# A change to a kernel

A Trainium2 kernel in raw Bass. Each change is traced through the code before it is run; then its result is given, and at the end why.

## The inputs

The reference program's inputs, by name, type and shape:

~~~text
x: float32 [64, 64, 256]
ctx_2048: float32 [64, 64, 256]
mask_1xSxS2_ff0: float32 [1, 64, 64]
L0_attn_W_in: float32 [256, 1288]
L0_attn_conv_w: float32 [768, 4]
L0_attn_conv_b: float32 [768]
L0_attn_dt_bias: float32 [8]
L0_attn_A_log: float32 [8]
L0_attn_D_param: float32 [8]
L0_attn_norm_w: float32 [512]
L0_attn_W_out: float32 [512, 256]
L0_xattn_Wq: float32 [256, 2048]
L0_xattn_bq: float32 [2048]
L0_xattn_Wk: float32 [256, 512]
L0_xattn_bk: float32 [512]
L0_xattn_Wv: float32 [256, 512]
L0_xattn_bv: float32 [512]
L0_xattn_Wo: float32 [2048, 256]
L0_xattn_qn_w: float32 [128]
L0_xattn_kn_w: float32 [128]
L0_ffn_w_gate: float32 [1024, 256]
L0_ffn_w_up: float32 [1024, 256]
L0_ffn_w_down: float32 [256, 1024]
L0_ffn_ln_weight: float32 [1024]
~~~

## The kernel

This version passes the check below. Parts that the changes do not touch are left out, as marked.

~~~python
from contextlib import ExitStack
import numpy as np
import concourse.bass as bass
from concourse import mybir
F32 = mybir.dt.float32
BF16 = mybir.dt.bfloat16
F32R = mybir.dt.float32r
ACT = mybir.ActivationFunctionType
ALU = mybir.AluOpType
AX = mybir.AxisListType
P = 128
SEQ = 64
# ... lines 13 to 36 left out
def after(eng, step, tiles):
    if not isinstance(tiles, int) or tiles > 0:
        eng.wait_ge(step.sem, tiles * step.rate - (step.rate - step.k - 1))
# ... lines 40 to 44 left out
def decoder_layer(nc, x, ctx_2048, mask, W_in, conv_w, conv_b, dt_bias, A_log, D_param, norm_w, W_out,
# ... lines 46 to 51 left out
    with ExitStack() as ctx:
# ... lines 53 to 141 left out
        o_lo = sb("o_lo", [P, NH, 2, SEQ], F32R)
        o_f = [ksq[:].rearrange("p a b -> p (a b)").rearrange("p (h l) -> p h l", h=8),
               th[:, 0:XCH, :].rearrange("p a b -> p (a b)").rearrange("p (h l) -> p h l", h=8)]
        wo_stage = stage[:, 1, :].rearrange("p (h n) -> p h n", h=NH // 2)
        wk = pT[:].rearrange("p j n -> p (j n)").rearrange("p (c n) -> p c n", c=DC)
        x_f = sb("x_f", [P, D])
        x3 = sb("x3", [P, D])
        f_st = sb("f_st", [P, 6])
        f_mv = sb("f_mv", [P, 4])
        f_xn = sb("f_xn", [P, D])
        f_qb = sb("f_qb", [P, D], BF16)
        f_qT = sb("f_qT", [P, DC, P], BF16)
        f_sc = sb("f_sc", [P, 20])
        f_c = sb("f_c", [P, 3])
        hh = sb("hh", [P, 2 * FF])
        h, hl = hh[:, 0:FF], hh[:, FF:2 * FF]
        h_sq = pr[:].rearrange("p j a e -> p (j a e)")
        wv = h_sq.rearrange("p (c n) -> p c n", c=DC)
        round_c = sb("round_c", [P, 1])
        w_stage = [qT[:].rearrange("p a h s -> p (a h s)"), stage[:, 0, :], hh[:]]
        w_abs = q2[:].rearrange("p a h s -> p (a h s)")
        h_q = sb("h_q", [P, 2 * FF], BF16)
        w_tern = [h_q[:]] * 3
        h_qb = h_q[:, 0:FF]
        h_qT = h_q[:, FF:2 * FF].rearrange("p (c n) -> p c n", c=FC)
        bank = [ctx.enter_context(nc.psum_tensor(f"bank{n}", [P, 512], F32)) for n in range(8)]
        M0, M1, M2, X0, X1, X2, F0, F1 = bank
        names = """p_waited v_waited g_waited sp_waited a_waited x_loaded c_loaded out_stored
          w_bc_l w_in_l w_conv w_rate w_bq w_qk w_skip w_out_l w_small w_q_l w_attn w_o_l w_kv w_gate_l w_up_l w_down_l
          c_memset c_ident c_select c_later c_consts c_round p_exp p_scaled p_wout p_qk p_hi p_lo p_ohi p_olo
          q_sum q_tot q_mean q_step q_bf q_t q_evac
          xm_loaded m_stats+m_mean m_veps+m_rstd m_xn m_T m_xnT m_X2+m_Z+m_X1 m_tapb+m_tapa
          m_raw+m_rl+m_nabs m_u m_up+m_rec+m_ratio m_log m_dt+m_dtA m_dAh+m_dAl m_Rh+m_Rl m_seg m_E m_tz m_zs
          m_tap m_convb+m_conva m_tb+m_ta m_bc+m_xs m_G m_Gm+m_Ma m_Xtr m_Xdt m_xd
          m_Y m_y+m_yf m_sq m_ssy m_v4+m_ry m_out m_x1
          x_hold x_copy x_stats+x_mean x_veps+x_rstd x_xn x_T x_TT x_K+x_V x_kb+x_vb x_ksq x_kv+x_rk+x_kh
# ... lines 178 to 184 stand in the diff
        s = {}
        for group in names:
            parts = group.split("+")
            shared = sem(group.replace("+", "_"))
            for k, part in enumerate(parts):
                s[part] = Step(shared, len(parts), k)
        x_Q = [s["x_Q0"], s["x_Q1"], s["x_Q2"], s["x_Q3"]]
        x_qb = [s["x_qb0"], s["x_qb1"], s["x_qb2"], s["x_qb3"]]
        x_q2 = [s["x_sq0"], s["x_sq1"], s["x_sq2"], s["x_sq3"]]
        x_S, x_s1, x_s2 = [s["x_S0"], s["x_S1"]], [s["x_scaled0"], s["x_scaled1"]], [s["x_masked0"], s["x_masked1"]]
        x_mx, x_s4, x_ex = [s["x_mx0"], s["x_mx1"]], [s["x_less0"], s["x_less1"]], [s["x_ex0"], s["x_ex1"]]
        x_sum, x_inv, x_p = [s["x_sum0"], s["x_sum1"]], [s["x_inv0"], s["x_inv1"]], [s["x_p0"], s["x_p1"]]
        x_PT, x_pT = [s["x_PT0"], s["x_PT1"]], [s["x_pT0"], s["x_pT1"]]
        x_O = [s["x_O0"], s["x_O1"]]
        x_oh = [[s["x_oh00"], s["x_oh01"]], [s["x_oh10"], s["x_oh11"]]]
        x_of = [s["x_of00"], s["x_of11"]]
        x_ol = [[s["x_ol00"], s["x_ol01"]], [s["x_ol10"], s["x_ol11"]]]
        x_PTbank = [X1, F1]
        x_Obank = [[X2, X1], [X0, F1]]
        x_Qbank = [X0, X1, X2, X0]
        m_mixed = [M0[:, 0:2 * P], M2[:, 2 * P:4 * P]]
        W_CONV, W_RATE, W_SKIP, W_QK, W_SMALL, W_ATTN = 2, 2, 3, 2, 3, 2
        block = ctx.enter_context(nc.Block())
        def tiles(i):
            return [i + 2 - k if 0 <= i + 2 - k < TILES else None for k in range(7)]
        @block.sync
        def _(sp):
            def row(v, n):
                return v.rearrange("(o n) -> o n", o=1).to_broadcast([P, n])
            sp.dma_start(x_in[:], x_t[0]).then_inc(s["x_loaded"].sem, 16)
            w_cols = W_in.rearrange("(c p) n -> p c n", p=P)
            sp.dma_start(w_in[:, :, 2 * DI:], w_cols[:, :, 2 * DI:]).then_inc(s["w_bc_l"].sem, 16)
            sp.dma_start(w_in[:, :, 0:2 * DI], w_cols[:, :, 0:2 * DI]).then_inc(s["w_in_l"].sem, 16)
            def load_x(t):
                after(sp, s["m_xn"], t)
                sp.sem_inc(s["sp_waited"].sem, 1)
# ... lines 221 to 261 left out
            for n, (w, cols) in enumerate(((w_gate, D), (w_up, D))):
                sp.dma_start(w_stage[n].rearrange("p (j n) -> p j n", n=cols), w.rearrange("(j p) n -> p j n", p=P)
# ... lines 264 to 293 left out
        def _(pool):
# ... lines 295 to 322 left out
            def m_norm(t):
                inv_sqrt(t, s["m_mean"], s["m_veps"], s["m_rstd"], m_mv, LN_EPS)
# ... lines 325 to 373 left out
            def x_khat(t):
                ready(s["x_ksq"], t + 1)
                g.tensor_scalar(kss[:, 1, :], kss[:, 0, :], 1.0 / HD, RMS_EPS, ALU.mult, ALU.add).then_inc(s["x_kv"].sem, 1)
                after(pool, s["x_kv"], t + 1)
                g.tensor_tensor(kss[:, 2, :], kss[:, 1, :], minus_half[:, 0:NKV], ALU.pow).then_inc(s["x_rk"].sem, 1)
                after(pool, s["x_rk"], t + 1)
                g.tensor_tensor(kb[:], kb[:], bcast(kss[:, 2, :].unsqueeze(2), [P, NKV, HD]),
                                ALU.mult).then_inc(s["x_kh"].sem, 1)
# ... lines 382 to 402 left out
            def x_o_low(t, n):
                after(pool, x_of[n], t + 1)
                heads = slice(8 * n, 8 * n + 8)
                g.tensor_tensor(o_lo[:, heads, n, :], o_f[n], o_hi[:, heads, n, :].bitcast(F32),
                                ALU.subtract).then_inc(x_ol[n][n].sem, 1)
            def w_o_low(n):
                pool.wait_ge(s["p_ohi"].sem, n + 1)
                heads = slice(8 * n, 8 * n + 8)
# ... lines 411 to 421 left out
            def f_rms(t):
                after(pool, s["f_c"], t + 1)
                after(pool, s["f_ss"], t + 1)
                g.tensor_tensor(f_sc[:, 8:9], f_sc[:, 7:8], f_sc[:, 7:8], ALU.mult).then_inc(s["f_cc"].sem, 1)
                after(pool, s["f_cc"], t + 1)
                g.tensor_tensor(f_sc[:, 9:10], f_sc[:, 8:9], f_sc[:, 4:5], ALU.mult).then_inc(s["f_css"].sem, 1)
                ready(s["f_css"], t + 1)
                g.tensor_scalar(f_sc[:, 10:11], f_sc[:, 9:10], 1.0 / FF, RMS_EPS, ALU.mult, ALU.add).then_inc(s["f_var"].sem, 1)
                after(pool, s["f_var"], t + 1)
                g.tensor_tensor(f_sc[:, 11:12], f_sc[:, 10:11], minus_half[:, 0:1], ALU.pow).then_inc(s["f_rr"].sem, 1)
                after(pool, s["f_rr"], t + 1)
                g.tensor_tensor(f_sc[:, 12:13], f_sc[:, 11:12], f_sc[:, 7:8], ALU.mult).then_inc(s["f_crr"].sem, 1)
            def body(ms, mn, m, xa, xb, f, fb, first=None):
                if xb is not None:
                    x_mask(xb, 0)
                    x_mask(xb, 1)
                if f is not None:
                    f_norm(f)
                if xb is not None:
                    x_sub(xb, 0)
                    x_sub(xb, 1)
                if m is not None:
                    m_decay_in(m)
                if xb is not None:
                    x_prob(xb, 0)
                    x_prob(xb, 1)
                if first == 1:
                    x_split(xa)
                    pool.wait_ge(s["w_qk"].sem, 16 * W_QK)
                    g.tensor_tensor(qk_w[:, 2:3], qk_w[:, 0:1], qk_w[:, 1:2], ALU.mult).then_inc(s["p_qk"].sem, 1)
                    pool.wait_ge(s["p_qk"].sem, 1)
                    g.tensor_scalar(qk_w[:, 2:3], qk_w[:, 2:3], float(HD) ** -0.5, None, ALU.mult).then_inc(s["p_qk"].sem, 1)
                    pool.wait_ge(s["p_hi"].sem, 1)
                    g.tensor_tensor(wk_lo[:], wk, wk_hi[:].bitcast(F32), ALU.subtract).then_inc(s["p_lo"].sem, 1)
                    pool.wait_ge(s["p_hi"].sem, 2)
# ... lines 457 to 462 stand in the diff
                    w_o_low(0)
                if first == 2:
                    w_o_low(1)
# ... lines 466 to 481 stand in the diff
                    g.tensor_scalar(a_neg[:], a_neg[:], -1.0, None, ALU.mult).then_inc(s["p_scaled"].sem, 1)
                    pool.wait_ge(s["p_scaled"].sem, 3)
# ... lines 484 to 493 stand in the diff
                    x_norm(m)
                if mn is not None:
                    m_dt_log(mn)
            m_norm(0)
            pool.wait_ge(s["w_conv"].sem, 16 * W_CONV)
            g.tensor_scalar(cw[:], cw[:], 0.5, None, ALU.mult).then_inc(s["p_scaled"].sem, 1)
            g.tensor_scalar(cb[:], cb[:], 0.5, None, ALU.mult).then_inc(s["p_scaled"].sem, 1)
            body(*tiles(-1), first=-1)
            body(*tiles(0), first=0)
            body(*tiles(1), first=1)
            pool.wait_ge(s["q_mean"].sem, 2)
            g.tensor_scalar(f_c[:, 0:1], wmean[:, 0:1], 0.5 / QMAX, None, ALU.mult).then_inc(s["c_consts"].sem, 1)
            g.tensor_scalar(f_c[:, 1:2], wmean[:, 1:2], 1.0 / QMAX, None, ALU.mult).then_inc(s["c_consts"].sem, 1)
            g.tensor_scalar(f_c[:, 2:3], wmean[:, 2:3], 1.0 / QMAX, None, ALU.mult).then_inc(s["c_consts"].sem, 1)
            pool.wait_ge(s["c_consts"].sem, 4)
            pool.wait_ge(s["w_small"].sem, 16 * W_SMALL)
            body(*tiles(2), first=2)
            for i in range(3, 5):
                body(*tiles(i))
            with pool.Fori(5, TILES - 2) as i:
                body(i + 2, i + 1, i, i - 1, i - 2, i - 3, i - 4)
            for i in range(TILES - 2, TILES + 4):
                body(*tiles(i))
        @block.scalar
        def _(act):
            sc = nc.scalar
            def row(v, n):
                return v.rearrange("(o n) -> o n", o=1).to_broadcast([P, n])
            act.dma_start(cb[:], conv_b.rearrange("(j p) -> p j", p=P), allow_slow_non_contiguous=True).then_inc(s["w_conv"].sem, 16)
            act.dma_start(cw[:], conv_w.rearrange("(j p) w -> p j w", p=P)).then_inc(s["w_conv"].sem, 16)
            act.dma_start(dtb[:], row(dt_bias, NHM)).then_inc(s["w_rate"].sem, 16)
            act.dma_start(a_neg[:], row(A_log, NHM)).then_inc(s["w_rate"].sem, 16)
            for u in range(2):
                act.dma_start(d_ch[u * HP:(u + 1) * HP, :],
                              D_param.rearrange("(j u) -> u j", u=2)[u:u + 1].to_broadcast([HP, XCH]),
# ... lines 529 to 546 left out
            def x_keep(t):
                after(act, s["x_hold"], t + 1)
                after(act, s["x_x2"], t)
                sc.copy(x_x[:], x_k[:]).then_inc(s["x_copy"].sem, 1)
            def f_keep(t):
                after(act, s["x_x2"], t + 1)
                after(act, s["f_x3"], t)
                sc.copy(x_f[:], x2[:]).then_inc(s["f_copy"].sem, 1)
# ... lines 555 to 582 left out
            def m_tanh_x(t):
                after(act, s["m_conva"], t + 1)
                sc.activation(th[:, 0:XCH, :], xc[:, 0:XCH, :], ACT.Tanh).then_inc(s["m_ta"].sem, 1)
# ... lines 586 to 596 left out
            def x_k_square(t, xb):
                after(act, s["x_kb"], t + 1)
                if xb is not None:
                    after(act, x_ol[0][0], xb + 1)
# ... lines 601 to 628 left out
            def x_o_high(t, n, a):
                if (n, a) == (0, 0):
                    after(act, s["x_out"], t)
                after(act, x_O[n], t + 1)
                sc.copy(o_hi[:, 8 * n:8 * n + 8, a, :],
                        x_Obank[n][a][:, :].rearrange("p (h l) -> p h l", h=8)).then_inc(x_oh[n][a].sem, 1)
            def x_o_copy(t, n):
                sc.copy(o_f[n], x_Obank[n][n][:, :].rearrange("p (h l) -> p h l", h=8)).then_inc(x_of[n].sem, 1)
            def w_o_high(n):
                act.wait_ge(s["w_o_l"].sem, 16 * n + 16)
                sc.copy(wo_hi[:, 8 * n:8 * n + 8, :], wo_stage).then_inc(s["p_ohi"].sem, 1)
            def f_T_copy(t):
                after(act, s["f_T"], t + 1)
                sc.copy(f_qT[:], F0[:, 0:P].bitcast(BF16).rearrange("p (c n) -> p c n", c=DC)).then_inc(s["f_qTc"].sem, 1)
            def f_tanh(t, n):
                after(act, (s["f_G0"], s["f_G1"])[n], t + 1)
                if n == 0:
                    after(act, s["f_cs"], t + 1)
                    after(act, s["f_hl"], t)
                sc.activation(h[:, n * 512:(n + 1) * 512], F1[:, :], ACT.Tanh,
                              scale=f_sc[:, 5:6]).then_inc((s["f_t0"], s["f_t1"])[n].sem, 1)
            def f_square(t):
                after(act, s["f_h1"], t + 1)
                after(act, s["f_css"], t)
                sc.activation(h_sq, h, ACT.Square, accum_out=f_sc[:, 4:5]).then_inc(s["f_ss"].sem, 1)
            def body(ms, mn, m, xa, xb, f, fb, first=None):
                if xa is not None:
                    x_T_copy(xa)
                if m is not None:
                    m_tap_x(m)
                if first == 0:
                    w_sum(1)
                if xa is not None:
                    x_q_bias(xa, 0)
                if xb is not None:
                    x_exp(xb, 0)
                if xa is not None:
                    x_q_square(xa, 0)
                if first == 1:
# ... lines 668 to 678 stand in the diff
                if m is not None:
                    m_decay(m)
                if xb is not None:
                    x_pT_copy(xb, 1)
                if xa is not None:
                    x_q_square(xa, 1)
                if first == 2:
                    act.wait_ge(s["q_bf"].sem, 2)
                if xb is not None:
                    x_o_high(xb, 0, 0)
                if mn is not None:
                    m_xnT_copy(mn)
                if first == -1:
                    act.wait_ge(s["w_rate"].sem, 16 * W_RATE)
                    sc.activation(a_neg[:], a_neg[:], ACT.Exp).then_inc(s["p_exp"].sem, 1)
                    act.wait_ge(s["p_scaled"].sem, 2)
                if first == 0:
                    w_sum(2)
# ... lines 697 to 706 stand in the diff
                if first == 1:
                    w_turned(0)
                if f is not None:
                    f_tanh(f, 0)
# ... lines 711 to 717 stand in the diff
                    w_ternary(0)
                    act.wait_ge(s["w_kv"].sem, 32)
                    sc.copy(wk_hi[:], wk).then_inc(s["p_hi"].sem, 1)
                    sc.copy(wv_hi[:], wv).then_inc(s["p_hi"].sem, 1)
                if f is not None:
                    f_tanh(f, 1)
                if xa is not None:
                    x_k_square(xa, xb)
                if first == 1:
                    w_ternary(1)
                if first == 2:
                    w_ternary(2)
                if mn is not None:
# ... lines 731 to 736 stand in the diff
                    m_tanh_z(mn)
                if mn is not None:
                    m_tanh_bc(mn)
                if first in (-1, 0, 1):
                    m_tanh_z(mn)
                if first == -1:
# ... lines 743 to 750 stand in the diff
                    x_kT_copy(xa)
                    x_keep(xa)
                if m is not None:
                    x_hold(m)
            act.wait_ge(s["c_round"].sem, 1)
            body(*tiles(-1), first=-1)
            body(*tiles(0), first=0)
            act.wait_ge(s["w_bq"].sem, 16)
            body(*tiles(1), first=1)
            w_turned(1)
            w_o_high(1)
            act.wait_ge(s["p_lo"].sem, 2)
            body(*tiles(2), first=2)
            for i in range(3, 5):
                body(*tiles(i))
            with act.Fori(5, TILES - 2) as i:
                body(i + 2, i + 1, i, i - 1, i - 2, i - 3, i - 4)
            for i in range(TILES - 2, TILES + 4):
                body(*tiles(i))
        @block.vector
        def _(dve):
            v = nc.vector
            def statistics(t, src, st, mv, stats, mean):
                v.bn_stats(st[:], src).then_inc(stats.sem, 1)
                after(dve, stats, t + 1)
                dve.sem_inc(s["v_waited"].sem, 1)
                v.bn_aggr(mv[:, 0:2], st[:]).then_inc(mean.sem, 1)
            def normalise(t, src, mv, xn, rstd, done):
                after(dve, rstd, t + 1)
                v.tensor_scalar(xn[:], src, mv[:, 0:1], mv[:, 3:4], ALU.subtract, ALU.mult).then_inc(done.sem, 1)
            def m_spread(t):
                count(dve, s["x_loaded"], t * 16 + 16)
                v.bn_stats(m_st[:], x_in[:]).then_inc(s["m_stats"].sem, 1)
            def m_average(t):
                after(dve, s["m_stats"], t + 1)
                dve.sem_inc(s["v_waited"].sem, 1)
                v.bn_aggr(m_mv[:, 0:2], m_st[:]).then_inc(s["m_mean"].sem, 1)
            def m_norm(t):
                after(dve, s["m_T"], t)
                normalise(t, x_in[:], m_mv, m_xn, s["m_rstd"], s["m_xn"])
# ... lines 791 to 815 left out
            def m_conv_bc(t):
                conv(t, M0, XCH, NCH, s["m_tapb"], s["m_convb"], 0)
            def m_conv_x(t):
                conv(t, M2, 0, XCH, s["m_tapa"], s["m_conva"], 2)
            def m_silu_bc(t):
                after(dve, s["m_tb"], t + 1)
                v.scalar_tensor_tensor(out=xc[:, XCH:NCH, :], in0=th[:, XCH:NCH, :], scalar=1.0,
                                       in1=xc[:, XCH:NCH, :], op0=ALU.add, op1=ALU.mult).then_inc(s["m_bc"].sem, 1)
# ... lines 824 to 827 left out
            def m_silu_z(t):
                after(dve, s["m_tz"], t + 1)
                v.scalar_tensor_tensor(out=zs[:], in0=zs[:], scalar=1.0, in1=M1[:, :].rearrange("p (j n) -> p j n", j=XCH),
                                       op0=ALU.add, op1=ALU.mult).then_inc(s["m_zs"].sem, 1)
            def m_weights(t):
                after(dve, s["m_G"], t + 1)
                v.tensor_tensor(gm[:], M0[:, 320:320 + SEQ], causal[:], ALU.mult).then_inc(s["m_Gm"].sem, 1)
            def m_mix(t):
                after(dve, s["m_Gm"], t + 1)
                after(dve, s["m_E"], t + 1)
                after(dve, s["m_Y"], t)
                v.tensor_tensor(mw[:], decay[:], bcast(gm[:, :].unsqueeze(1), [P, NHM, SEQ]), ALU.mult).then_inc(s["m_Ma"].sem, 1)
# ... lines 840 to 844 left out
            def m_skip(t):
# ... lines 846 to 849 left out
                for a in range(2):
                    tokens = slice(a * SEQ, (a + 1) * SEQ)
# ... lines 852 to 876 left out
            def x_vb_add(t):
                after(dve, s["x_V"], t + 1)
                v.tensor_tensor(vb[:], X0[:, :], bv_r[:], ALU.add).then_inc(s["x_vb"].sem, 1)
            def x_o_low(t, n, a):
                after(dve, x_oh[n][a], t + 1)
                heads = slice(8 * n, 8 * n + 8)
                v.tensor_tensor(o_lo[:, heads, a, :], x_Obank[n][a][:, :].rearrange("p (h l) -> p h l", h=8),
                                o_hi[:, heads, a, :].bitcast(F32), ALU.subtract).then_inc(x_ol[n][a].sem, 1)
# ... lines 885 to 890 left out
            def x_q_mean(t):
                after(dve, s["x_ssT"], t + 2)
                v.tensor_scalar(rq[:, 0, :].rearrange("p (a r g) -> p a r g", a=2, r=2),
                                M2[:, 2 * P:4 * P].rearrange("p (a g r) -> p a r g", a=2, g=NG)[:, :, 0:2, :],
                                1.0 / HD, RMS_EPS, ALU.mult, ALU.add).then_inc(s["x_qv"].sem, 1)
# ... lines 896 to 900 left out
                                ALU.mult).then_inc(x_s1[a].sem, 1)
            def x_max(t, n):
                after(dve, x_s2[n], t + 1)
                v.tensor_reduce(mx[:, n, 0, :], pr_half[n], AX.X, ALU.max).then_inc(x_mx[n].sem, 1)
            def x_total(t, n):
                after(dve, x_ex[n], t + 1)
                v.tensor_reduce(mx[:, n, 1, :], pr_half[n], AX.X, ALU.add).then_inc(x_sum[n].sem, 1)
                after(dve, x_sum[n], t + 1)
                v.reciprocal(mx[:, n, 2, :], mx[:, n, 1, :]).then_inc(x_inv[n].sem, 1)
            def x_residual(t):
                after(dve, s["x_out"], t + 1)
                after(dve, s["x_copy"], t + 1)
                after(dve, s["f_copy"], t)
                v.tensor_tensor(x2[:], X1[:, 0:D], x_x[:], ALU.add).then_inc(s["x_x2"].sem, 1)
            def f_stats(t):
                after(dve, s["x_x2"], t + 1)
                statistics(t, x2[:], f_st, f_mv, s["f_stats"], s["f_mean"])
            def f_norm(t):
                normalise(t, x2[:], f_mv, f_xn, s["f_rstd"], s["f_xn"])
            def f_range(t):
                after(dve, s["f_xn"], t + 1)
                v.tensor_reduce(f_sc[:, 0:1], f_xn[:], AX.X, ALU.max, apply_absolute_value=True).then_inc(s["f_am"].sem, 1)
                after(dve, s["f_am"], t + 1)
                v.tensor_scalar(f_sc[:, 1:2], f_sc[:, 0:1], QUANT_EPS, None, ALU.max).then_inc(s["f_am2"].sem, 1)
                after(dve, s["f_am2"], t + 1)
                v.reciprocal(f_sc[:, 2:3], f_sc[:, 1:2]).then_inc(s["f_r"].sem, 1)
                after(dve, s["f_r"], t + 1)
                v.tensor_scalar(f_sc[:, 3:4], f_sc[:, 2:3], QMAX, None, ALU.mult).then_inc(s["f_s"].sem, 1)
            def f_quant(t):
                after(dve, s["f_s"], t + 1)
                v.tensor_scalar(f_xn[:], f_xn[:], f_sc[:, 3:4], ROUND, ALU.mult, ALU.add).then_inc(s["f_q1"].sem, 1)
                after(dve, s["f_q1"], t + 1)
                v.tensor_scalar(f_qb[:], f_xn[:], ROUND, None, ALU.subtract).then_inc(s["f_q2"].sem, 1)
            def f_gate(t, n):
                cols = slice(n * 512, (n + 1) * 512)
# ... lines 936 to 941 stand in the diff
            def f_weight(t):
                after(dve, s["f_h1"], t + 1)
                v.tensor_tensor(hl, h, lnw[:], ALU.mult).then_inc(s["f_hl"].sem, 1)
            def f_highest(t):
                after(dve, s["f_hl"], t + 1)
                v.tensor_reduce(f_sc[:, 13:14], hl, AX.X, ALU.max, apply_absolute_value=True).then_inc(s["f_amh"].sem, 1)
            def f_hquant(t):
                after(dve, s["f_amh"], t + 1)
                after(dve, s["f_crr"], t + 1)
                v.tensor_scalar(f_sc[:, 14:15], f_sc[:, 13:14], f_sc[:, 12:13], QUANT_EPS,
                                ALU.mult, ALU.max).then_inc(s["f_max"].sem, 1)
                after(dve, s["f_max"], t + 1)
                v.reciprocal(f_sc[:, 15:16], f_sc[:, 14:15]).then_inc(s["f_inv"].sem, 1)
                v.tensor_scalar(f_sc[:, 17:18], f_sc[:, 14:15], f_c[:, 2:3], None, ALU.mult).then_inc(s["f_dq"].sem, 1)
                after(dve, s["f_inv"], t + 1)
                v.tensor_scalar(f_sc[:, 16:17], f_sc[:, 15:16], f_sc[:, 12:13], QMAX,
                                ALU.mult, ALU.mult).then_inc(s["f_qs"].sem, 1)
                after(dve, s["f_qs"], t + 1)
                v.tensor_scalar(hl, hl, f_sc[:, 16:17], ROUND, ALU.mult, ALU.add).then_inc(s["f_hq1"].sem, 1)
                after(dve, s["f_hq1"], t + 1)
                count(dve, s["f_hT"], t * 16)
                v.tensor_scalar(h_qb, hl, ROUND, None, ALU.subtract).then_inc(s["f_hq2"].sem, 1)
            def f_residual(t):
                after(dve, s["f_out"], t + 1)
                after(dve, s["f_dq"], t + 1)
                after(dve, s["f_copy"], t + 1)
                count(dve, s["out_stored"], t * 16)
                v.scalar_tensor_tensor(out=x3[:], in0=F0[:, 0:D], scalar=f_sc[:, 17:18], in1=x_f[:],
                                       op0=ALU.mult, op1=ALU.add).then_inc(s["f_x3"].sem, 1)
            def w_means():
                dve.wait_ge(s["q_tot"].sem, 1)
                v.tensor_scalar(wmean[:], F0[:, 0:3], 1.0 / (D * FF), QUANT_EPS, ALU.mult, ALU.max).then_inc(s["q_mean"].sem, 1)
                dve.wait_ge(s["q_mean"].sem, 1)
                v.reciprocal(winv[:], wmean[:]).then_inc(s["q_mean"].sem, 1)
                dve.wait_ge(s["q_mean"].sem, 2)
            def w_round(n):
                v.tensor_scalar(w_stage[n], w_stage[n], winv[:, n:n + 1], ROUND, ALU.mult, ALU.add).then_inc(s["q_step"].sem, 1)
                dve.wait_ge(s["q_step"].sem, 2 * n + 1)
                v.tensor_scalar(w_stage[n], w_stage[n], ROUND - 1.0, ROUND + 1.0, ALU.max, ALU.min).then_inc(s["q_step"].sem, 1)
            def body(ms, mn, m, xa, xb, f, fb, first=None):
# ... lines 982 to 993 stand in the diff
                if xb is not None:
                    x_total(xb, 0)
                    x_total(xb, 1)
                if xa is not None:
# ... lines 998 to 1046 stand in the diff
                    m_residual(m)
                    x_stats(m)
                if first == -1:
                    dve.wait_ge(s["w_rate"].sem, 16 * W_RATE)
                if mn is not None:
# ... lines 1052 to 1088 stand in the diff
            v.memset(later[SEQ:P, 0:SEQ], 0.0).then_inc(s["c_select"].sem, 1)
            v.tensor_copy(causal[0:SEQ, :], upper[0:SEQ, 0:SEQ]).then_inc(s["c_select"].sem, 1)
            v.tensor_copy(causal[SEQ:P, :], upper[SEQ:P, SEQ:P]).then_inc(s["c_select"].sem, 1)
            dve.wait_ge(s["c_select"].sem, 5)
            v.tensor_copy(later_r[:], later[:]).then_inc(s["c_later"].sem, 1)
            m_spread(0)
            m_average(0)
            m_norm(0)
            body(*tiles(-1), first=-1)
            body(*tiles(0), first=0)
            dve.wait_ge(s["w_bq"].sem, 16)
            body(*tiles(1), first=1)
            body(*tiles(2), first=2)
            dve.wait_ge(s["q_evac"].sem, 6)
            dve.wait_ge(s["c_consts"].sem, 4)
            dve.wait_ge(s["w_small"].sem, 16 * W_SMALL)
            for i in range(3, 5):
                body(*tiles(i))
            with dve.Fori(5, TILES - 2) as i:
                body(i + 2, i + 1, i, i - 1, i - 2, i - 3, i - 4)
            for i in range(TILES - 2, TILES + 4):
                body(*tiles(i))
        @block.tensor
        def _(pe):
            mm = nc.tensor.matmul
            def split_product(out, left, right, first, last):
                mm(out, left[0], right[0], start=first, stop=False)
                mm(out, left[0], right[1], start=False, stop=False)
                return mm(out, left[1], right[0], start=False, stop=last)
            def m_transpose(t):
                after(pe, s["m_xn"], t + 1)
                after(pe, s["m_Gm"], t)
                for c in range(DC):
                    last = nc.tensor.transpose(M0[:, c * P:(c + 1) * P], m_xn[:, c * P:(c + 1) * P], ident[:])
                last.then_inc(s["m_T"].sem, 1)
            def m_project_bc(t):
# ... lines 1125 to 1154 left out
            def m_scores(t):
                after(pe, s["m_bc"], t + 1)
                for a in range(2):
                    half = slice(a * SEQ, (a + 1) * SEQ)
# ... lines 1159 to 1165 left out
            def m_mix(t, mn):
                if mn is not None:
                    after(pe, s["m_xnT"], mn + 1)
                after(pe, s["m_Ma"], t + 1)
                after(pe, s["m_Xdt"], t + 1)
                pe.sem_inc(s["p_waited"].sem, 1)
                for j in range(XCH):
                    for a in range(2):
                        rows = slice(a * SEQ, (a + 1) * SEQ)
                        for u in range(2):
                            last = mm(m_mixed[a][u * HP:(u + 1) * HP, j * SEQ:(j + 1) * SEQ], xdt[rows, 2 * j + u, :],
                                      mw[rows, 2 * j + u, :], start=True, stop=True)
                last.then_inc(s["m_Y"].sem, 1)
# ... lines 1179 to 1238 left out
            def x_values(t):
                after(pe, x_ol[1][0], t)
                for c in range(DC):
                    last = split_product(X0[:, :], (c_hi[:, c, :], c_lo[:, c, :]), (wv_hi[:, c, :], wv_lo[:, c, :]),
                                         c == 0, c == DC - 1)
                last.then_inc(s["x_V"].sem, 1)
            def x_k_turn(t):
                after(pe, s["x_kh"], t + 1)
                for n in range(NKV):
                    last = nc.tensor.transpose(X2[:, n * P:(n + 1) * P], kb[:, n, :], ident[:])
                last.then_inc(s["x_KT"].sem, 1)
            def x_scores(t, a):
                if a == 0:
                    after(pe, s["x_kT"], t + 1)
                    after(pe, s["x_vb"], t + 1)
                else:
                    after(pe, s["x_x2"], t)
                for j in range(NPAIR):
                    for u in range(2):
                        last = mm((X0, X1)[a][u * SEQ:(u + 1) * SEQ, j * SEQ:(j + 1) * SEQ], qT[:, a, 2 * j + u, :],
                                  kT[:, j // 2, a * SEQ:(a + 1) * SEQ], start=True, stop=True)
                last.then_inc(x_S[a].sem, 1)
            def x_p_turn(t, n, xa):
                after(pe, x_p[n], t + 1)
                if xa is not None and n == 0:
                    after(pe, x_qb[1], xa + 1)
                for j in range(4 * n, 4 * n + 4):
                    last = nc.tensor.transpose(x_PTbank[n][:, (j % 4) * P:(j % 4 + 1) * P],
                                               pr[:, j, :, :].rearrange("p a e -> p (a e)"), ident[:])
                last.then_inc(x_PT[n].sem, 1)
            def x_attend(t, n, xa):
                after(pe, x_pT[n], t + 1)
                if xa is not None:
                    after(pe, x_qb[2 + n], xa + 1)
                for kv in range(2 * n, 2 * n + 2):
                    for a in range(2):
                        rows = slice(a * SEQ, (a + 1) * SEQ)
                        last = mm(x_Obank[n][a][:, (kv % 2) * 256:(kv % 2 + 1) * 256], vb[rows, kv * HD:(kv + 1) * HD],
                                  pT[rows, 2 * kv:2 * kv + 2, :], start=True, stop=True)
                last.then_inc(x_O[n].sem, 1)
# ... lines 1279 to 1285 stand in the diff
                if half == 1:
                    last.then_inc(s["x_out"].sem, 1)
            def f_transpose(t):
                after(pe, s["f_q2"], t + 1)
                after(pe, s["f_x3"], t)
                for c in range(DC):
                    last = nc.tensor.transpose(F0[:, c * 64:(c + 1) * 64].bitcast(BF16), f_qb[:, c * P:(c + 1) * P], identb[:])
                last.then_inc(s["f_T"].sem, 1)
            def f_up(t, n, xb):
                if n == 0:
                    if xb is not None:
                        after(pe, x_of[1], xb + 1)
                    after(pe, s["f_qTc"], t + 1)
                else:
                    after(pe, s["f_g0"], t + 1)
                for c in range(DC):
                    last = mm(F1[:, :], f_qT[:, c, :], wgT[:, c, n * 512:(n + 1) * 512], start=(c == 0), stop=(c == DC - 1))
                last.then_inc((s["f_G0"], s["f_G1"])[n].sem, 1)
                if n == 1:
                    after(pe, s["f_h0"], t + 1)
                for c in range(DC):
                    last = mm(F0[:, :], f_qT[:, c, :], wuT[:, c, n * 512:(n + 1) * 512], start=(c == 0), stop=(c == DC - 1))
                last.then_inc((s["f_U0"], s["f_U1"])[n].sem, 1)
            def f_down(t):
                count(pe, s["f_hT"], t * 16 + 16)
                after(pe, s["f_h1"], t + 1)
                for j in range(FC):
                    last = mm(F0[:, 0:D], h_qT[:, j, :], wdT[:, j, :], start=(j == 0), stop=(j == FC - 1))
                last.then_inc(s["f_out"].sem, 1)
            def w_total():
                pe.wait_ge(s["q_sum"].sem, 3)
                mm(F0[:, 0:3], ones[:], wsum[:], start=True, stop=True).then_inc(s["q_tot"].sem, 1)
            def w_turn(n):
                pe.wait_ge(s["q_bf"].sem, n + 1)
                if n == 0:
# ... lines 1321 to 1332 left out
            def body(ms, mn, m, xa, xb, f, fb, first=None):
# ... lines 1334 to 1363 left out
                if mn is not None:
                    m_transpose(mn)
                if xb is not None:
                    x_attend(xb, 1, xa)
                if m is not None:
                    m_mix(m, mn)
# ... lines 1370 to 1390 left out
                if mn is not None:
                    m_project_bc(mn)
# ... lines 1393 to 1398 left out
                if mn is not None:
                    m_project_z(mn)
# ... lines 1401 to 1445 left out
~~~

## The check

Each version is built for the chip and then run in the instruction-level simulator with its race detector on. The run must end, and the outputs must be finite and agree with the reference within bounds. A version can fail by a data race, a semaphore race, a deadlock, NaN or inf, wrong values, a read of memory that it has not written, or a refusal by the build. The simulator fills memory that was never written with NaN and refuses most reads of bytes that still belong to an earlier tile.

## Change 1, to the kernel above

~~~diff
--- before.py
+++ after.py
@@ -178,7 +178,7 @@
           x_chi+x_clo x_KT x_kT x_Q0+x_Q1+x_Q2+x_Q3 x_qb1 x_qb0+x_qb2+x_qb3 x_sq0+x_sq1+x_sq2+x_sq3 x_ss x_ssc x_ssT x_qv x_rq
           x_S0+x_S1 x_scaled0+x_scaled1 x_masked0+x_masked1 x_mx0+x_mx1 x_less0+x_less1 x_ex0+x_ex1
           x_sum0+x_inv0+x_sum1+x_inv1 x_p0+x_p1 x_PT0+x_PT1 x_pT0+x_pT1 x_O0+x_O1
-          x_oh00+x_of00+x_oh11+x_oh10+x_of11+x_oh01 x_ol00+x_ol11 x_ol10+x_ol01 x_out x_x2
+          x_oh00+x_of00+x_oh11+x_oh01+x_of11+x_oh10 x_ol00+x_ol11 x_ol01+x_ol10 x_out x_x2
           f_copy f_stats+f_mean f_veps+f_rstd f_xn f_am+f_am2+f_r+f_s f_q1+f_q2 f_T f_qTc
           f_G0+f_U0+f_G1+f_U1 f_t0+f_t1 f_g0+f_h0+f_g1+f_h1 f_ss f_hl f_amh f_cs
           f_su+f_c+f_cc+f_css+f_var+f_rr+f_crr f_max+f_inv+f_dq+f_qs f_hq1+f_hq2 f_hT f_out f_x3""".split()
@@ -457,6 +457,8 @@
                     g.tensor_tensor(wv_lo[:], wv, wv_hi[:].bitcast(F32), ALU.subtract).then_inc(s["p_lo"].sem, 1)
                 if first == 0:
                     pool.wait_ge(s["w_skip"].sem, 16 * W_SKIP)
+                if ms is not None and first not in (0, 1):
+                    m_norm(ms)
                 if m is not None:
                     m_skip(m)
                 if first == 1:
@@ -466,16 +468,15 @@
                     pool.wait_ge(s["p_olo"].sem, 2)
                 if xa is not None and first != 1:
                     x_split(xa)
-                if xb is not None:
-                    x_o_low(xb, 0)
                 if first == 0:
                     pool.wait_ge(s["w_out_l"].sem, 16)
                     g.tensor_tensor(w_out[:], w_out[:], bcast(nw[:, :].unsqueeze(2), [P, XCH, D]), ALU.mult).then_inc(s["p_wout"].sem, 1)
-                if ms is not None:
+                if first in (0, 1):
                     m_norm(ms)
                 if f is not None:
                     f_scales(f)
                 if xb is not None:
+                    x_o_low(xb, 0)
                     x_o_low(xb, 1)
                 if first == -1:
                     pool.wait_ge(s["p_exp"].sem, 1)
@@ -484,10 +485,11 @@
                 if first in (0, 1):
                     m_rms(m)
                 if xa is not None:
-                    x_khat(xa)
                     x_rms(xa)
                 if m is not None and first not in (0, 1):
                     m_rms(m)
+                if xa is not None:
+                    x_khat(xa)
                 if f is not None:
                     f_rms(f)
                 if m is not None:
@@ -668,11 +670,10 @@
                     w_o_high(0)
                 if xb is not None:
                     x_exp(xb, 1)
+                if m is not None:
+                    m_tanh_x(m)
                 if xa is not None:
                     x_q_bias(xa, 2)
-                if m is not None:
-                    m_tanh_x(m)
-                if xa is not None:
                     x_q_bias(xa, 3)
                 if xb is not None:
                     x_pT_copy(xb, 0)
@@ -697,10 +698,11 @@
                 if xb is not None:
                     x_o_copy(xb, 0)
                     x_o_high(xb, 1, 1)
-                    x_o_high(xb, 1, 0)
+                    x_o_high(xb, 0, 1)
+                if f is not None:
+                    f_T_copy(f)
+                if xb is not None:
                     x_o_copy(xb, 1)
-                if f is not None:
-                    f_T_copy(f)
                 if xa is not None:
                     x_q_square(xa, 2)
                     x_q_square(xa, 3)
@@ -711,7 +713,7 @@
                 if m is not None:
                     m_square(m)
                 if xb is not None:
-                    x_o_high(xb, 0, 1)
+                    x_o_high(xb, 1, 0)
                 if xa is not None or m is not None:
                     x_sums_copy(xa, m)
                 if first == 0:
@@ -731,6 +733,7 @@
                     m_dt_exp(mn)
                 if f is not None:
                     f_square(f)
+                    f_keep(f)
                 if mn is not None:
                     m_tap_bc(mn)
                 if mn is not None and first not in (-1, 0, 1):
@@ -743,8 +746,6 @@
                     w_sum(0)
                 if first == 2:
                     w_turned(2)
-                if f is not None:
-                    f_keep(f)
                 if first == 1:
                     act.wait_ge(s["p_qk"].sem, 2)
                 if xa is not None:
@@ -936,6 +937,8 @@
                 after(dve, (s["f_t0"], s["f_t1"])[n], t + 1)
                 v.scalar_tensor_tensor(out=h[:, cols], in0=h[:, cols], scalar=1.0, in1=F1[:, :],
                                        op0=ALU.add, op1=ALU.mult).then_inc((s["f_g0"], s["f_g1"])[n].sem, 1)
+            def f_value(t, n):
+                cols = slice(n * 512, (n + 1) * 512)
                 after(dve, (s["f_g0"], s["f_g1"])[n], t + 1)
                 after(dve, (s["f_U0"], s["f_U1"])[n], t + 1)
                 v.tensor_tensor(h[:, cols], h[:, cols], F0[:, :], ALU.mult).then_inc((s["f_h0"], s["f_h1"])[n].sem, 1)
@@ -982,12 +985,10 @@
                 if xb is not None:
                     x_scale(xb, 0)
                     x_scale(xb, 1)
-                if m is not None:
-                    m_weights(m)
+                    x_max(xb, 0)
                 if ms is not None and first not in (-1, 0, 1):
                     m_spread(ms)
                 if xb is not None:
-                    x_max(xb, 0)
                     x_max(xb, 1)
                 if m is not None:
                     m_conv_x(m)
@@ -998,49 +999,58 @@
                     x_q_bias(xa, 1)
                 if fb is not None:
                     f_residual(fb)
-                if m is not None:
+                if ms is not None and first not in (-1, 0, 1):
+                    m_average(ms)
+                if m is not None:
+                    m_weights(m)
                     m_silu_x(m)
                 if f is not None:
                     f_norm(f)
                     f_range(f)
-                if ms is not None and first not in (-1, 0, 1):
-                    m_average(ms)
-                if m is not None:
+                if m is not None:
+                    m_mix(m)
                     m_xdt(m)
-                    m_mix(m)
                 if f is not None:
                     f_quant(f)
                 if first == 2:
                     w_round(2)
                 if first in (-1, 0, 1):
                     m_spread(ms)
+                if first == -1:
+                    m_average(ms)
+                    m_norm(ms)
+                if ms is not None and first not in (-1, 0, 1):
+                    m_norm(ms)
                 if m is not None:
                     m_skip(m)
                 if first == 2:
                     dve.wait_ge(s["p_olo"].sem, 2)
-                if xb is not None:
-                    x_o_low(xb, 1, 0)
                 if m is not None:
                     m_gate(m)
-                if first in (-1, 0, 1):
+                if first in (0, 1):
                     m_average(ms)
                 if first == 0:
                     w_means()
                     w_round(0)
                 if first == 1:
                     w_round(1)
-                if ms is not None and first != 0:
                     m_norm(ms)
-                if first == 1:
                     dve.wait_ge(s["w_attn"].sem, 16 * W_ATTN)
+                if xb is not None:
+                    x_o_low(xb, 0, 1)
                 if xa is not None:
                     x_kv(xa)
                 if f is not None:
                     f_gate(f, 0)
-                if xb is not None:
-                    x_o_low(xb, 0, 1)
+                    f_value(f, 0)
+                if xb is not None:
+                    x_o_low(xb, 1, 0)
                 if f is not None:
                     f_gate(f, 1)
+                if xa is not None:
+                    x_q_mean(xa)
+                if f is not None:
+                    f_value(f, 1)
                 if first == 0:
                     m_total(m)
                     m_norm(ms)
@@ -1052,37 +1062,36 @@
                     m_dt(mn)
                 if m is not None and first != 0:
                     m_total(m)
-                if xa is not None:
-                    x_q_mean(xa)
                 if first == -1:
                     dve.wait_ge(s["p_scaled"].sem, 2)
                 if mn is not None:
                     m_dt_ratio(mn)
+                if xa is not None:
+                    x_vb_add(xa)
                 if f is not None:
                     f_weight(f)
-                if mn is not None:
-                    m_conv_bc(mn)
-                if f is not None:
-                    f_highest(f)
                 if first == 0:
                     x_norm(m)
-                if first in (-1, 0, 1):
-                    m_silu_bc(mn)
                 if m is not None and first != 0:
                     m_residual(m)
                     x_stats(m)
+                if f is not None:
+                    f_highest(f)
+                if mn is not None and first not in (-1, 0, 1):
+                    m_silu_z(mn)
                 if mn is not None:
+                    m_conv_bc(mn)
+                if first in (-1, 0, 1):
+                    m_silu_bc(mn)
                     m_silu_z(mn)
-                if xa is not None:
-                    x_vb_add(xa)
                 if f is not None:
                     f_hquant(f)
                 if xb is not None:
                     x_residual(xb)
+                if mn is not None and first not in (-1, 0, 1):
+                    m_silu_bc(mn)
                 if m is not None and first != 0:
                     x_norm(m)
-                if mn is not None and first not in (-1, 0, 1):
-                    m_silu_bc(mn)
                 if xb is not None:
                     f_stats(xb)
             dve.wait_ge(s["c_select"].sem, 2)
@@ -1279,7 +1288,7 @@
             def x_output(t, half):
                 if half == 0:
                     after(pe, x_ol[1][1], t + 1)
-                    after(pe, x_ol[0][1], t + 1)
+                    after(pe, x_ol[1][0], t + 1)
                 for n in range(half * NH // 2, (half + 1) * NH // 2):
                     last = split_product(X1[:, 0:D], (o_hi[:, n, :, :], o_lo[:, n, :, :]), (wo_hi[:, n, :], wo_lo[:, n, :]),
                                          n == 0, n == NH - 1)
~~~

### Trace

1. Hunks in order.
 - Names: the shared semaphore order becomes oh00, of00, oh11, oh01, of11, oh10, and the pair ol10+ol01 becomes ol01+ol10.
 - Pool: `m_norm(ms)` goes before `m_skip` except at first 0 and 1; `x_o_low(xb, 0)` goes next to `x_o_low(xb, 1)`; `x_khat` goes behind `x_rms` and `m_rms`.
 - Scalar: `m_tanh_x` earlier; O copies reordered (X2, F1, X1, X0 banks); `f_T_copy` before `x_o_copy(xb, 1)`; `f_keep` earlier.
 - Vector: `f_gate` is split into `f_gate` and `f_value`; `m_weights`, `m_average`, `m_mix`, `m_norm`, both `x_o_low`, `x_q_mean`, `x_vb_add`, `m_residual`, `m_silu_z`, `m_silu_bc` move.
 - Tensor: `x_output` waits for `x_ol[1][0]` instead of `x_ol[0][1]`.

2. Do the scalar increments match the new name order? The body emits `x_o_high(xb, 0, 0)`, `x_o_copy(xb, 0)`, `x_o_high(xb, 1, 1)`, `x_o_high(xb, 0, 1)`, `x_o_copy(xb, 1)`, then `x_o_high(xb, 1, 0)`. That is oh00, of00, oh11, oh01, of11, oh10, rate 6. For tile 0 the thresholds are 1 to 6; for tile 10, 61 to 66. One engine makes all six in order, so each threshold names its own step.

3. Vector pair ol01+ol10, rate 2: the body calls `x_o_low(xb, 0, 1)` then `x_o_low(xb, 1, 0)`. Tile 0 gives 1 then 2; tile 10 gives 21 then 22. The pool pair ol00+ol11 still comes in the order n = 0, n = 1. Both match.

4. Does `x_output` overwrite X1 too early, having lost its wait on ol01? X1 is `x_Obank[0][1]`, read by oh01 and ol01. `after(pe, x_ol[1][0], t + 1)` is now 2(t+1), the second of the pair, which cannot be reached before ol01 has counted. ol11 likewise covers ol00. All four o_lo parts are covered, and oh10 and oh01 precede their ol steps.

5. Other O banks. X0 is read by oh10 and ol10; `x_values` holds `after(pe, x_ol[1][0], t)`, count 2·xa, which is both steps of tile xb = xa − 1. F1 is read by oh11 and of11; `f_up` waits for `x_of[1]`, threshold 6t+5, past oh11 at 6t+3. No bank is released early by these lines.

6. The aliases of o_f. o_f[0] is ksq: `x_k_square` waits for `x_ol[0][0]` of xb, so the later pool read is guarded. Could that wait close a cycle now that the read follows `f_scales`? `x_k_square` already follows `f_tanh(f, 1)`, which rests on f_G1, f_g0, f_t0 and then f_cs. If f_cs comes from the unprinted `f_scales`, the dependence existed already; either way nothing printed closes a loop.

 o_f[1] is th. Can the earlier `m_tanh_x` overwrite it before the pool has read it? It waits for m_conva; vector's `m_conv_x` follows last body's `x_residual`, which waits for x_out, which waits for ol11. The read is finished. In the other direction, `x_o_copy(xb, 1)` must follow `m_silu_x`; it is behind x_O[1] as before, and with f present also behind f_T, f_q2 and `f_quant`, later than `m_silu_x`. At body 2 f is None, and the order rests on unprinted tensor lines.

7. Split of `f_gate`. `f_value` defines its own `cols` and waits for its f_g and f_U steps. Vector order is g0, h0, g1, `x_q_mean`, h1, matching f_g0+f_h0+f_g1+f_h1. Does `x_q_mean` between them starve the tensor engine? `f_up(1)` needs g0 and h0 only, both earlier. `x_sums_copy` on scalar lies before `f_tanh(f, 1)`, and `f_gate(f, 1)` already needs that tanh. No printed wait closes a cycle.

8. `x_o_low(xb, 1, 0)` now follows `f_gate(f, 0)` and `f_value(f, 0)`, and oh10 follows `f_tanh(f, 0)`. This needs `f_up(f, 0)` before `x_values` and `x_output` on the tensor queue. Formerly `x_output` waited for ol01, itself behind `f_gate(f, 0)`, so that half is an old requirement. The place of `x_values` is in the omitted lines.

9. Norm of ms, steady body (i = 10: ms 12, mn 11, m 10). Vector `m_norm(12)` waits for pool m_rstd and for m_T count 12, tile 11. Pool `m_norm(12)` waits for m_mean, from `m_average(12)`, earlier on vector. Tensor `m_transpose(11)` waits for m_Gm of tile 10, from `m_weights(10)`, also earlier on vector. Could a tensor wait ahead of that transpose need vector work that now follows `m_norm`? `m_skip` and `m_gate` need m_Y if they read the mixed result, and `m_mix` is issued after the transpose; both `x_o_low` steps need attention results, and `x_attend(xb, 1)` is also after it. That direction is clear.

10. `m_weights` now follows `f_residual(fb)`. M0 stays protected by `after(pe, s["m_Gm"], t)` before the transpose. If `f_down(fb)` were issued behind that transpose there would be a cycle; its place is omitted.

11. First bodies. first = −1: ms = 1; `m_spread(1)`, `m_average(1)`, `m_norm(1)` on vector, with pool `m_norm(1)` reached because −1 is outside (0, 1). m_T count 1 comes from `m_transpose(0)`, fed by the prologue's `m_norm(0)`. first = 0: average in its place, norm after `m_total`. first = 1: average, `w_round(1)`, norm. first = 2: the steady form on both engines. Each tile has exactly one spread, average and norm; tail bodies with ms None skip all three on both engines.

12. Remaining shared orders. m_Gm+m_Ma: `m_weights` then `m_mix`. m_bc+m_xs and m_tb+m_ta: the bc step of mn in one body, the x step in the next. x_kv+x_rk+x_kh stay inside `x_khat`; x_rq is a separate semaphore. All agree.

13. Late vector moves. `m_silu_z` before `m_conv_bc`: scalar's steady `m_tanh_z(mn)` precedes `m_tanh_bc(mn)`, so it does not need m_convb. For first −1, 0 and 1 the tanh order is bc then z, and vector does conv, silu_bc, silu_z. `f_keep(f)` waits for x_x2 of the previous body and f_x3 of fb, earlier on vector. `x_residual(xb)` waits for f_copy of f, available sooner. `x_vb_add` waits for x_V; tensor order also puts the vb reads of `x_attend` before it. `m_residual` ahead of `m_conv_bc` needs m_out free of m_convb; that line is omitted.

14. Pool `x_khat` behind `m_rms`: kb and kss keep their own waits. Whether `x_k_turn` stands ahead of the projection that feeds `m_dt` is not printed.

15. Forecast: every increment order, guard and first body in the printed lines closes. What is left is the order of step 6 at body 2, and a deadlock through tensor queue positions that are not shown (steps 8, 10, 13, 14). The riskiest new access is `x_output` writing X1, closed by ol10 being second in its pair. A pass is the likelier outcome.

Verdict before the run: it passes the check (chance of passing: 72 in 100).

### Result

The version passed the check. It also gave the right result on a Trainium2 chip.

## Why change 1 passed

A near version deadlocked:

~~~text
DeadlockException: Deadlock detected!
simulate(): machine quiescent with 62 timeline(s) still parked — deadlock:
  core 0 I-1315: parked on SemWait { wait: SyncWait { sync_type: semaphore, id: 165, ant_name: Some("m_convb_m_conva"), wait_mode: sem_ge_imm, wait_value: Some(1), wait_reg: None }, receive_overhead_ns: 8 }
  core 0 I-2255: parked on SemWait { wait: SyncWait { sync_type: semaphore, id: 162, ant_name: Some("m_tz"), wait_mode: sem_ge_imm, wait_value: Some(1), wait_reg: None }, receive_overhead_ns: 7 }
[cut]
~~~

From that version to this one:

~~~diff
--- before.py
+++ after.py
@@ -1078,12 +1078,16 @@
                 if f is not None:
                     f_highest(f)
+                if mn is not None and first not in (-1, 0, 1):
+                    m_silu_z(mn)
                 if mn is not None:
+                    m_conv_bc(mn)
+                if first in (-1, 0, 1):
+                    m_silu_bc(mn)
                     m_silu_z(mn)
-                    m_conv_bc(mn)
                 if f is not None:
                     f_hquant(f)
                 if xb is not None:
                     x_residual(xb)
-                if mn is not None:
+                if mn is not None and first not in (-1, 0, 1):
                     m_silu_bc(mn)
                 if m is not None and first != 0:
~~~

The easiest place to break was the vector order of `m_silu_z`, `m_conv_bc` and `m_silu_bc`, because scalar uses two orders. In steady bodies scalar runs `m_tanh_z(mn)` before `m_tanh_bc(mn)`. With `if first in (-1, 0, 1):` it runs `m_tanh_bc` first and `m_tanh_z` after it.

The near version put `m_silu_z(mn)` ahead of `m_conv_bc(mn)` in every body. In body −1, with mn = 0, vector waits for m_tz ≥ 1. Scalar makes m_tz only behind `m_tanh_bc(0)`, which by its name and the message waits for m_convb, whose threshold is 1·2 − (2 − 0 − 1) = 1. Only vector's `m_conv_bc(0)`, stuck behind `m_silu_z`, can supply it. The message shows both waits: I-1315 on `m_convb_m_conva` ≥ 1, likely scalar, and I-2255 on `m_tz` ≥ 1, likely vector. It names no engine.

Here `if mn is not None and first not in (-1, 0, 1):` guards the early `m_silu_z`. The first bodies run `m_conv_bc`, `m_silu_bc`, `m_silu_z`, matching scalar. The deciding rule comes from the code: each engine issues its own list in order, so a wait must not stand ahead of the work that lets its producer proceed.

The trace in hindsight. The forecast was right. Step 13 decided the real risk: it set scalar's steady order, z before bc, against the first bodies' order, bc before z, and matched vector to each. It did not spell out the cycle that a single order would cause, and step 15 ranked the X1 write as riskier.

The thresholds 61 to 66, 21 and 22, 6t+3 and 6t+5 recount correctly.

Steps 6, 8, 10, 13 and 14 left points to omitted lines, mostly tensor queue positions. The pass settles that none of them deadlocks under the check, and the chip run gave the right result.

To carry over. When a wait is moved earlier on one engine, compare its new place with the producer engine's order in every variant of the body, the start-up bodies included, since steady and first bodies may issue the same pair in opposite orders.
